# Two layers of causal attention and top-two expert routing over eight sequences

A Trainium2 kernel in raw Bass, and a series of changes to it. Each change is traced through the code, then its result is given.

The kernel runs sixteen runs, one per batch entry and layer, as a software pipeline of 48 steps per run; every engine walks the same `PROGRAM` of steps and picks its work by fixed step offsets. Scores are matmuls over bf16 parts of queries and keys, and two extra rows carry each row's negated maximum against rows of ones, so PSUM holds the score already shifted for the scalar engine's exponentials. The tensor engine rotates through three PSUM banks read mainly by the vector engine (`mx_full`, `mx_read`) and four read mainly by the scalar engine (`st_full`, `st_read`). Pool prepares constants, masks diagonal probabilities, and scatters and gathers token rows for the experts, while the sync engine moves weights, tokens and query and key parts through DRAM. Counting semaphores order all of it, and raw attention weights borrow `otok` and `attn` before those buffers are needed.

## The inputs

The reference program's inputs, by name, type and shape:

~~~text
L0_attn_x: float32 [8, 1024, 256]
L0_attn_Wq: float32 [256, 256]
L0_attn_Wk: float32 [256, 256]
L0_attn_Wv: float32 [256, 256]
L0_attn_Wo: float32 [256, 256]
L0_ffn_W_gate: float32 [256, 8]
L0_ffn_b_gate: float32 [8]
L0_ffn_W1: float32 [8, 256, 256]
L0_ffn_b1: float32 [8, 256]
L0_ffn_W2: float32 [8, 256, 256]
L0_ffn_b2: float32 [8, 256]
L1_attn_Wq: float32 [256, 256]
L1_attn_Wk: float32 [256, 256]
L1_attn_Wv: float32 [256, 256]
L1_attn_Wo: float32 [256, 256]
L1_attn_bo: float32 [256]
L1_ffn_We: float32 [8, 256, 256]
L1_ffn_be: float32 [8, 256]
L1_ffn_Wg: float32 [256, 8]
L1_ffn_bg: float32 [8]
~~~

## The kernel

This version passes the check below. Parts that the changes do not touch are left out, as marked.

~~~python
from contextlib import ExitStack
import concourse.bass as bass
from concourse import mybir
F32 = mybir.dt.float32
BF16 = mybir.dt.bfloat16
I32 = mybir.dt.int32
ALU = mybir.AluOpType
ACT = mybir.ActivationFunctionType
AX_X = mybir.AxisListType.X
P = 128
BANK = 512
NB, T, D = 8, 1024, 256
H, DH = 16, 16
E = 8
GR = 16
EPS = 1e-5
TINY = 1e-12
LOWEST = -3.0e38
LAYERS = 2
NT = T // P
KD = D // P
GH = 4
NG = H // GH
HS = 32
VW = DH + 1
VROW = H * VW + HS - VW
CH = T // BANK
HT = NT // CH
NP = 2 * KD
STACK = 6 * DH
MROWS = 2
SROWS = STACK + MROWS
BLOCKS = ((0, 3), (0, 2), (0, 1)), ((0, 3), (1, 3), (2, 3))
NR = NB * LAYERS
def layer(q):
    return q % (2 * LAYERS) // 2
def batch(q):
    return q // (2 * LAYERS) * 2 + q % 2
NSETS = CH * NG
UNITS = [(n, k) for n in range(NSETS) for k in range((n // NG + 1) * HT)]
NU = len(UNITS)
FIRST = [min(u for u in range(NU) if UNITS[u][0] == n) for n in range(NSETS)]
LAST = [max(u for u in range(NU) if UNITS[u][0] == n) for n in range(NSETS)]
def pieces_of(n):
    c = n // NG
    return [(j, t, a, min(a + BANK, (t + 1) * P)) for a in range(0, (c + 1) * BANK, BANK)
            for j in range(GH) for t in range(c * HT, (c + 1) * HT)]
PIECES = [(n, k) for n in range(NSETS) for k in range(len(pieces_of(n)))]
PER_STEP = len(PIECES) // NU
MAX0 = -10
TURN = [MAX0 + (max(i for i, (m, _) in enumerate(PIECES) if m == n) + 1) // PER_STEP for n in range(NSETS)]
assert len(PIECES) == PER_STEP * NU and all(a + 1 < b for a, b in zip(TURN, FIRST))
NTILE = 2 * T // P + E - 1
SLOTS = NTILE * P
XRING, WRING, YRING, GRING = 2, 3, 2, 8
W_OUT, W_BIAS, W_ALL = KD * D, 2 * KD * D, 2 * KD * D + KD
NPICK = 2 * NT
STATS = {0: (-46, -45), 1: (-40, -39)}
DEVIATIONS = {0: -44, 1: -38}
NORMALISE = {0: (-43, -42), 1: (-37, -36)}
XT = {(0, 0): -41, (0, 1): -40, (1, 0): -35, (1, 1): -34}
VALUES = (-39, -38, -37, -36, -33, -32, -31, -30)
GATES = -29
GATE_PLACES = [0, 2, 3] + list(range(8, 19)) + list(range(24, 36))
GATE_ROWS = GATES + 5
SCATTER = tuple(-21 + a // 2 for a in range(NPICK))
PROJ = {(0, 0): -28, (0, 1): -26, (0, 2): -20, (0, 3): -18, (1, 0): -12, (1, 1): -10, (1, 2): -4, (1, 3): -2}
LOAD_Q = (-19, -15, -8, 0, 4, 8, 12, 16)
LOAD_K = (-19, -15, -8, 0, -6, 1, 24, 32)
TILE0 = -11
GATHER = tuple(38 + a // 2 for a in range(NPICK))
COMBINE = tuple(a + 3 for a in GATHER)
OT = (17, 49)
Y = (21, 29, 50, 51)
STORE = (46, 52)
LOAD_X = (-48, -42)
END = max(STORE) + 1
PACK0, ATTENTION1, ORDER, PACK1 = -40, 1, (-35, 10), 4
BEGIN = min(STATS[0])
def run_at(g, d):
    q, rest = divmod(g - d, NU)
    return q if rest == 0 and 0 <= q < NR else None
def at_step(g, steps):
    keys = steps.items() if isinstance(steps, dict) else enumerate(steps)
    return [(k, run_at(g, d)) for k, d in keys if run_at(g, d) is not None]
def unit(g):
    q, u = divmod(g, NU)
    return (q, u) if 0 <= q < NR else None
def maxima_at(g):
    q, s = divmod(g - MAX0, NU)
    return [(q, *PIECES[s * PER_STEP + m]) for m in range(PER_STEP)] if 0 <= q < NR else []
def tile_turned(g, later=0):
    q, s = divmod(g - later - TILE0, NU)
    return (q, s // 2) if 0 <= q < NR and s % 2 == 0 and s // 2 < NTILE else None
def tile_hidden(g):
    tile = tile_turned(g, 1)
    return tile if tile and layer(tile[0]) == 0 else None
def tile_out(g, later=0):
    for stage, of in ((1, 1), (2, 0)):
        tile = tile_turned(g, stage + later)
        if tile and layer(tile[0]) == of:
            return tile
    return None
def set_ended(g):
    return [(q, n) for n, q in at_step(g, [u + 2 for u in LAST])]
def unit_cols(u):
    n, k = UNITS[u]
    c = n // NG
    a = max(c * BANK, k * P)
    return a, (c + 1) * BANK - a
def is_diag(u):
    n, k = UNITS[u]
    return k >= n // NG * HT
DIAG_NO = {u: n for n, u in enumerate(u for u in range(NU) if is_diag(u))}
NDIAG = len(DIAG_NO)
MXRING, STRING = 3, 4
# ... lines 117 to 154 left out
MX, ST = uses()
def attention_moe_kernel(nc, A, out):
    ctx = ExitStack()
    with ctx:
        def sb(name, shape, dt=F32):
            return ctx.enter_context(nc.sbuf_tensor(name, shape, dt))
        def sem(name):
            return ctx.enter_context(nc.semaphore(name))
# ... lines 163 to 174 left out
        xn = sb("xn", [P, NT, D])
        xnT = sb("xnT", [P, KD, T])
        parts = sb("parts", [P, KD, 2, 3, BANK], BF16)
        rest = sb("rest", [P, 2, BANK])
        k_first = sb("k_first", [P, NG, GH, BANK], BF16)
        k_second = sb("k_second", [P, 2, GH, BANK], BF16)
        qs = sb("qs", [P, NG, GH, BANK], BF16)
        v = sb("v", [P, 2, NT, VROW])
        probs = sb("probs", [P, 2, GH, BANK])
        oraw = sb("oraw", [P, BANK])
        otok = sb("otok", [P, HT, D])
        attn = sb("attn", [P, KD, BANK])
        wqk_raw = [m[:].rearrange("p a b -> p (a b)").rearrange("p (m k n) -> p m k n", m=2, k=KD) for m in (otok, attn)]
        gateT = sb("gateT", [GR, 2, T])
        mask = sb("mask", [P, P], BF16)
        ident = sb("ident", [P, P])
        identb = sb("identb", [P, P], BF16)
        osum = sb("osum", [P, 2, HT, GH])
        stats = sb("stats", [P, NT, 6])
        mv = sb("mv", [P, NT, 2])
        rstd = sb("rstd", [P, NT])
        half = sb("half", [P, NT])
        rmax = sb("rmax", [P, 2, GH * HT])
        rmax0 = sb("rmax0", [P, GH * HT])
        scratch = sb("scratch", [P, 1])
        mparts = sb("mparts", [P, MROWS * GH * HT], BF16)
        mT = sb("mT", [MROWS * GH * HT, P], BF16)
# ... lines 202 to 228 left out
        qk_dram = nc.dram_tensor("qk_parts", (2, CH, NG, 2, 3, DH * GH, BANK), BF16, kind="Internal").ap()
        w_dram = [nc.dram_tensor(f"w_tiles{l}", (E * P, n), F32, kind="Internal").ap()
                  for l, n in enumerate((W_ALL, KD * D))]
        xg_dram = [nc.dram_tensor(f"x_slots{c}", (SLOTS, D), F32, kind="Internal").ap() for c in range(2)]
        y_dram = [nc.dram_tensor(f"y_slots{c}", (SLOTS, D), F32, kind="Internal").ap() for c in range(2)]
        def bank(name):
            return ctx.enter_context(nc.psum_tensor(name, [P, BANK], F32))
# ... lines 236 to 282 left out
        PROGRAM = range(BEGIN, NR * NU + END - NU)
        def apart(eng):
            eng.sem_inc(waits_passed, 1)
        def need(eng, s, n):
            if n > 0:
                eng.wait_ge(s, n)
        def mx_done(*key):
            return MX[key] + 1
        def st_done(*key):
            return ST[key] + 1
        def own_chain(eng, s):
            count = [0]
            def link(ins):
                count[0] += 1
                ins.then_inc(s, 1)
                eng.wait_ge(s, count[0])
            return link
        def parts_no(q, c, n):
            return (q * CH + c) * NP + n
        def tile_no_of(q, t):
            return q * NTILE + t
        @block.sync
        def _(sp):
            def load(dst, src, s):
                sp.dma_start(dst, src).then_inc(s, 16)
            def load_attention(l):
                load(wqk_raw[l][:, 0], A["wk"][l].rearrange("(k p) n -> p k n", p=P), w_attn[l])
# ... lines 310 to 314 left out
            def x_rows(q, c):
                return x[:, q % 2, c * HT:(c + 1) * HT]
            def load_x(q, c):
                sp.dma_start(x_rows(q, c),
                             A["x"][batch(q)].rearrange("(c t p) d -> c p t d", p=P, c=CH)[c]).then_inc(x_loaded[q % 2][c], 16)
            def store_x(q, c):
                sp.wait_ge(mx_read, mx_done("y", q, 2 * c + 1))
                sp.wait_ge(combined, q * NPICK + (c + 1) * NPICK // CH)
                sp.dma_start(out[batch(q)].rearrange("(c t p) d -> c p t d", p=P, c=CH)[c],
                             x_rows(q, c)).then_inc(x_stored[q % 2][c], 16)
            def store_parts(q, c, tile):
                for m in range(2):
                    sp.wait_ge(parts_ready, parts_no(q, c, 2 * tile + m) + 1)
                    for half_tile in range(2):
                        rows = slice(half_tile * DH * GH, (half_tile + 1) * DH * GH)
                        sp.dma_start(qk_dram[q % 2, c, 2 * tile + half_tile, m].rearrange("a p t -> p a t"),
                                     parts[rows, tile, m]).then_inc(qk_stored[tile], 16)
            def load_stack(q, n, m, buf, s):
                c, g = n // NG, n % NG
                sp.wait_ge(qk_stored[g // 2], (q * CH + c + 1) * 64)
                src = qk_dram[q % 2, c, g, m].rearrange("a (d h) t -> (a d) (h t)", h=GH)
                row = 0
                for a, b in BLOCKS[m]:
                    rows = (b - a) * DH
                    sp.dma_start(buf[row:row + rows].rearrange("p h t -> p (h t)"),
                                 src[a * DH:b * DH]).then_inc(s, 16)
                    row += rows
            def scores_done(q, n):
                if q >= 0:
                    sp.wait_ge(st_read, st_done("unit", q, LAST[n], GH - 1))
            def load_q(q, n):
                scores_done(*((q, n - NG) if n >= NG else (q - 1, n + NG)))
                load_stack(q, n, 1, qs[:, n % NG], q_loaded[n % NG])
# ... lines 348 to 354 left out
            def load_maxima(q, n):
                sp.wait_ge(mx_read, mx_done("turn", q, n))
                for a in range(MROWS):
                    row = qs[STACK + a:STACK + a + 1, n % NG].rearrange("p h (n q) -> p (h n) q", q=P)
                    sp.dma_start(row, mT[a * GH * HT:(a + 1) * GH * HT, :]).then_inc(mrow_loaded, 16)
            def load_tokens(q, t):
                m = tile_no_of(q, t)
                if t == 0:
                    sp.wait_ge(scattered, (q + 1) * NPICK * 16)
                if m >= XRING:
                    sp.wait_ge(st_full, st_done("tokens", *divmod(m - XRING, NTILE)))
                sp.dma_start(xg[:, m % XRING], xg_dram[q % 2][t * P:(t + 1) * P]).then_inc(xg_loaded[m % XRING], 16)
            def load_weights(q, t):
                m = tile_no_of(q, t)
                l = layer(q)
                if t == 0:
                    sp.wait_ge(experts_ready, q + 1)
                    sp.wait_ge(w_packed[l], 16 * (3 if l == 0 else 1) * E)
                if m >= WRING:
                    sp.wait_ge(st_full, st_done("out", *divmod(m - WRING, NTILE)))
                width = W_ALL if l == 0 else KD * D
                e = sp.value_load(expert[0:1, q % 2, t:t + 1], min_val=0, max_val=E - 1)
                sp.dma_start(wt[:, m % WRING, 0:width], w_dram[l][bass.ds(e * P, P)]).then_inc(wt_loaded[m % WRING], 16)
            def store_tile(q, t):
                m = tile_no_of(q, t)
                sp.wait_ge(st_read, st_done("out", q, t))
                sp.dma_start(y_dram[q % 2][t * P:(t + 1) * P], ys[:, m % YRING]).then_inc(y_stored[m % YRING], 16)
            def step(g):
                if tile_out(g, 1):
                    store_tile(*tile_out(g, 1))
                if tile_turned(g, -2):
                    load_tokens(*tile_turned(g, -2))
                if tile_turned(g, -1):
                    load_weights(*tile_turned(g, -1))
                for n, q in at_step(g - 1, TURN):
                    load_maxima(q, n)
                for (c, n), q in at_step(g - 2, PROJ):
                    if n % 2:
                        store_parts(q, c, n // 2)
                for n, q in at_step(g, LOAD_Q):
                    load_q(q, n)
                for n, q in at_step(g, LOAD_K):
                    load_k(q, n)
                for c, q in at_step(g, STORE):
                    if layer(q) == LAYERS - 1:
                        store_x(q, c)
                for c, q in at_step(g, LOAD_X):
                    if q >= 2 and layer(q) == 0:
                        sp.wait_ge(x_stored[q % 2][c], 16 * (batch(q) // 2))
                        load_x(q, c)
            for c in range(CH):
                load_x(0, c)
            load_attention(0)
            for c in range(CH):
                load_x(1, c)
            sp.wait_ge(cleared, 1)
            for c in range(2):
                sp.dma_start(xg_dram[c].rearrange("(p r) d -> p r d", p=P),
                             ys[:, 0].unsqueeze(1).broadcast_to([P, NTILE, D])).then_inc(slots_clear, 16)
            for g in PROGRAM:
                step(g)
            for c in range(CH):
                for b in range(2):
                    sp.wait_ge(x_stored[b][c], 16 * (NB // 2))
        @block.gpsimd
        def _(pool):
            link = own_chain(pool, pool_done)
            def deviations(q, c):
                ts = slice(c * HT, (c + 1) * HT)
                pool.wait_ge(stat_ready, q * CH + c + 1)
                link(pool.tensor_scalar(rstd[:, ts], mv[:, ts, 1], EPS, None, ALU.add))
                pool.tensor_tensor(rstd[:, ts], rstd[:, ts], half[:, 0:HT], ALU.pow).then_inc(rstd_ready, 1)
            def scatter(q, a):
                if a == 0:
                    pool.wait_ge(slots_clear, 2 * 16)
                    pool.wait_ge(slots_ready, q + 1)
                pool.indirect_dma_start(
                    out=xg_dram[q % 2], out_offset=bass.IndirectOffsetOnAxis(ap=slot[:, q % 2, a:a + 1], axis=0),
                    in_=xn[:, a // 2], in_offset=None).then_inc(scattered, 16)
            def gather(q, a):
                m = q * NPICK + a
                if a == 0:
                    for n in range(YRING):
                        last = max(i for i in range(tile_no_of(q + 1, 0)) if i % YRING == n)
                        pool.wait_ge(y_stored[n], 16 * (last // YRING + 1))
                need(pool, combined, m - GRING + 1)
                pool.indirect_dma_start(
# ... lines 442 to 444 left out
            def causal(q, u):
                pool.wait_ge(st_read, st_done("unit", q, u, GH - 1))
                tri = probs[:, u % 2, :, 0:P]
                pool.affine_select(out=tri, in_=tri, compare_op=ALU.is_ge, fill=0.0, base=0,
                                   pattern=[[0, GH], [1, P]], channel_multiplier=-1).then_inc(masked, 1)
            def low_parts(q, c, n):
                pool.wait_ge(mid_ready, parts_no(q, c, n) + 1)
                m = 2 if n % 2 == 0 else 0
                pool.tensor_tensor(parts[:, n // 2, n % 2, m], rest[:, n % 2], parts[:, n // 2, n % 2, 1],
                                   ALU.subtract).then_inc(parts_ready, 1)
            def step(g):
                for c, q in at_step(g, DEVIATIONS):
                    deviations(q, c)
                if unit(g) and is_diag(unit(g)[1]):
                    causal(*unit(g))
                for (c, n), q in at_step(g - 1, PROJ):
                    low_parts(q, c, n)
                for a, q in at_step(g, SCATTER):
                    scatter(q, a)
                for a, q in at_step(g, GATHER):
                    gather(q, a)
            pool.memset(half[:], -0.5)
            pool.memset(ys[:, 0], 0.0).then_inc(cleared, 1)
            for m in (ident, identb):
                link(pool.memset(m[:], 0.0))
            link(pool.affine_select(out=ident[:], in_=ident[:], compare_op=ALU.not_equal, fill=1.0, base=0,
                                    pattern=[[-1, P]], channel_multiplier=1))
            pool.affine_select(out=identb[:], in_=identb[:], compare_op=ALU.not_equal, fill=1.0, base=0,
                               pattern=[[-1, P]], channel_multiplier=1).then_inc(consts, 1)
            for b in range(2):
                pool.memset(v[:, b, :, H * VW:VROW], 0.0)
                sums_col = v[:, b, :, 0:H * VW].rearrange("p t (h d) -> p t h d", d=VW)[:, :, :, DH:VW]
                pool.memset(sums_col, 1.0)
            for m in (mask, gate, earlier, before):
                link(pool.memset(m[:], 0.0))
            pool.affine_select(out=mask[:], in_=mask[:], compare_op=ALU.is_ge, fill=LOWEST, base=0,
                               pattern=[[-1, P]], channel_multiplier=1)
            pool.affine_select(out=earlier[:], in_=earlier[:], compare_op=ALU.is_ge, fill=1.0, base=0,
                               pattern=[[-1, E], [1, E]], channel_multiplier=0)
            pool.affine_select(out=before[:], in_=before[:], compare_op=ALU.is_ge, fill=1.0, base=0,
                               pattern=[[-1, P]], channel_multiplier=1)
            pool.memset(ones[:], 1.0)
            pool.iota(steps[:], pattern=[[0, E], [P, NT]], base=0, channel_multiplier=0,
                      allow_small_or_imprecise_dtypes=True)
            pool.iota(tile_no[:], pattern=[[1, NTILE], [0, E]], base=0, channel_multiplier=0,
                      allow_small_or_imprecise_dtypes=True)
            link(pool.memset(gate[:, :, E:E + 1], 1.0))
            pool.sem_inc(consts, 1)
            for g in PROGRAM:
                step(g)
                if g == DEVIATIONS[1]:
                    pool.wait_ge(rstd_ready, CH)
                    link(pool.memset(k_first[STACK:P], 1.0))
                    pool.memset(k_second[STACK:P], 1.0).then_inc(k_ones, 1)
                    pool.wait_ge(k_ones, 1)
        @block.scalar
        def _(act):
            load = lambda dst, src, s: act.dma_start(dst, src).then_inc(s, 16)
            def pack_expert(l, e):
                rows = slice(e * P, (e + 1) * P)
# ... lines 505 to 519 left out
            def full(*key):
                act.wait_ge(st_full, ST[key] + 1)
                return pst[ST[key] % STRING]
            def exponentials(q, u, j):
                w = unit_cols(u)[1]
                if j == 0:
                    need(act, probs_used, q * NU + u - 1)
                ps = full("unit", q, u, j)
                act.activation(probs[:, u % 2, j, 0:w], ps[:, 0:w], ACT.Exp, scale=DH ** -0.5).then_inc(st_read, 1)
            def take_tokens(q, t):
                m = tile_no_of(q, t)
                ps = full("tokens", q, t)
                act.activation(xgT[:, m % 2].rearrange("p k q -> p (k q)"), ps[:, 0:KD * P],
                               ACT.Copy).then_inc(st_read, 1)
# ... lines 534 to 541 left out
            def take_result(q, t):
                m = tile_no_of(q, t)
                if m >= YRING:
                    act.wait_ge(y_stored[m % YRING], 16 * (m // YRING))
                ps = full("out", q, t)
                act.activation(ys[:, m % YRING], ps[:, 0:D], ACT.Copy).then_inc(st_read, 1)
            def take_set(q, n):
                act.wait_ge(probs_used, q * NU + LAST[n] + 1)
                if (q, n) != (0, 0):
                    last = divmod(q * NSETS + n - 1, NSETS)
                    act.wait_ge(mx_full, mx_done("set", *last))
                act.activation(oraw[:], po[:], ACT.Copy).then_inc(o_read, 1)
            def take_x(q, c, k):
                ps = full("xT", q, c, k)
                act.activation(xnT[:, k, c * BANK:(c + 1) * BANK], ps[:], ACT.Copy).then_inc(st_read, 1)
            def high_parts(q, c, n):
                need(act, qk_stored[n // 2], (q * CH + c) * 64)
                act.wait_ge(mx_full, mx_done("proj", q, c, n))
                m = 0 if n % 2 == 0 else 2
                act.activation(parts[:, n // 2, n % 2, m], pmx[MX["proj", q, c, n] % MXRING][:],
                               ACT.Copy).then_inc(hi_ready, 1)
            def middle_parts(q, c, n):
                act.wait_ge(mx_read, mx_done("proj", q, c, n))
                act.activation(parts[:, n // 2, n % 2, 1], rest[:, n % 2], ACT.Copy).then_inc(mid_ready, 1)
            def take_values(q, t):
                if q == 0 and t == 0:
                    act.wait_ge(consts, 2)
                if q >= 2 and t == 0:
                    act.wait_ge(probs_used, (q - 1) * NU)
# ... lines 571 to 576 left out
            def take_output(q, c, k):
                if (q, c) != (0, 0):
                    last = divmod(q * CH + c - 1, CH)
                    act.wait_ge(mx_full, mx_done("y", last[0], 2 * last[1] + 1))
                ps = full("oT", q, c, k)
                act.activation(attn[:, k], ps[:], ACT.Copy).then_inc(st_read, 1)
            def step(g):
                if tile_turned(g):
                    take_tokens(*tile_turned(g))
                if unit(g):
                    exponentials(*unit(g), 0)
                for q, n in set_ended(g):
                    take_set(q, n)
                if tile_hidden(g):
                    take_hidden(*tile_hidden(g))
                if unit(g):
                    exponentials(*unit(g), 1)
                for (c, n), q in at_step(g - 1, PROJ):
                    middle_parts(q, c, n)
                for (c, k), q in at_step(g, XT):
                    take_x(q, c, k)
                for (c, n), q in at_step(g, PROJ):
                    high_parts(q, c, n)
                for t, q in at_step(g, VALUES):
                    take_values(q, t)
                if unit(g):
                    exponentials(*unit(g), 2)
                if tile_out(g):
                    take_result(*tile_out(g))
                if unit(g):
                    exponentials(*unit(g), 3)
                for _, q in at_step(g, [GATES + 1]):
                    if layer(q) == 1:
                        act.wait_ge(logits_ready, q // 4 * 2 + q % 2 + 1)
                        act.activation(graw[:], gs[:], ACT.Exp).then_inc(gexp_ready, 1)
                for c, q in at_step(g, OT):
                    for k in range(KD):
                        take_output(q, c, k)
            act.wait_ge(consts, 1)
            act.activation(scratch[:], half[:, 0:1], ACT.Exp)
            for g in PROGRAM:
# ... lines 618 to 625 left out
        def _(dve):
            link = own_chain(dve, dve_done)
            def full(*key):
                dve.wait_ge(mx_full, MX[key] + 1)
                return pmx[MX[key] % MXRING]
            def statistics(q, c, half_chunk):
                ts = range(c * HT + half_chunk * 2, c * HT + half_chunk * 2 + 2)
                if half_chunk == 0:
# ... lines 634 to 637 left out
                    else:
                        dve.wait_ge(mx_read, mx_done("y", q - 2, 2 * CH - 1))
                for t in ts:
                    ins = dve.bn_stats(stats[:, t], x[:, q % 2, t])
# ... lines 642 to 648 left out
                    dve.wait_ge(rstd_ready, q * CH + c + 1)
                    if q >= 1 and c == 0:
                        dve.wait_ge(scattered, q * NPICK * 16)
                for t in range(c * HT + half_chunk * 2, c * HT + half_chunk * 2 + 2):
                    dve.tensor_scalar(xn[:, t], x[:, q % 2, t], mv[:, t, 0:1], rstd[:, t:t + 1], ALU.subtract,
                                      ALU.mult).then_inc(xn_ready, 1)
            def maximum(q, n, k):
                j, t, a, b = pieces_of(n)[k]
                col = j * HT + t % HT
                if k == 0 and q * NSETS + n >= 2:
                    dve.wait_ge(msplit_ready, q * NSETS + n - 1)
                src = full("max", q, n, k)[:, 0:b - a]
                dst = rmax0[:, col:col + 1] if b < (t + 1) * P else rmax[:, n % 2, col:col + 1]
                dve.tensor_reduce(dst, src, AX_X, ALU.max).then_inc(mx_read, 1)
            def gates(q, part):
                l = layer(q)
                tile_e = lambda a: a[:].unsqueeze(2).broadcast_to([P, NT, E])
                value, picked = gs[:], gate[:, :, 0:E]
                other = value.unsqueeze(2).broadcast_to([P, NT, E, E])
                own = value.unsqueeze(3).broadcast_to([P, NT, E, E])
                if part == 0:
                    if q == 0:
                        dve.wait_ge(consts, 2)
                    dve.wait_ge(st_read, st_done("v", q, NT - 1))
                    dve.wait_ge(w_attn[l], 96)
                    link(dve.tensor_tensor(value, graw[:], bg[l][:].unsqueeze(1).broadcast_to([P, NT, E]), ALU.add))
# ... lines 675 to 709 left out
                elif part == 14:
                    dve.wait_ge(mx_read, mx_done("pos", q))
                    link(dve.tensor_tensor(over[:], place[:, NT].unsqueeze(2).broadcast_to([P, E, NT]), steps[:],
                                           ALU.is_gt))
# ... lines 714 to 728 left out
                elif part == 20:
                    with nc.allow_low_precision(reason="whole numbers below 4096"):
                        dve.tensor_reduce(slot[:, q % 2], sel[:].rearrange("p t k e -> p (t k) e"), AX_X,
                                          ALU.add).then_inc(slots_ready, 1)
                elif part == 21:
                    link(dve.tensor_tensor(tcmp[:], base[:].unsqueeze(1).broadcast_to([P, NTILE, E]), tile_no[:],
# ... lines 735 to 745 left out
                elif part == 25:
                    dve.tensor_scalar(expert[:, q % 2, 0:NTILE], tsum[:], -1.0, None, ALU.add).then_inc(experts_ready, 1)
            def attention_output(q, n):
                g, c = n % NG, n // NG
# ... lines 750 to 758 left out
                dve.tensor_tensor(dst.rearrange("p t (h d) -> p t h d", d=DH), src[:, :, :, 0:DH],
                                  total.unsqueeze(3).broadcast_to([P, HT, GH, DH]),
                                  ALU.mult).then_inc(mx_read, 1)
            def add_attention(q, b):
                if b == 2:
                    dve.wait_ge(combined, (q + 1) * NPICK)
                ps = full("y", q, b)
                rows = x[:, q % 2, 2 * b:2 * b + 2].rearrange("p t d -> p (t d)")
                dve.tensor_tensor(rows, ps[:], rows, ALU.add).then_inc(mx_read, 1)
            def combine(q, a):
                m = q * NPICK + a
                dve.wait_ge(gathered[m % GRING], 16 * (m // GRING + 1))
                if a == 0:
                    dve.wait_ge(mx_read, mx_done("y", q, 1))
                if a % 2:
                    dve.wait_ge(combined, m)
                row = x[:, q % 2, a // 2]
                dve.scalar_tensor_tensor(out=row, in0=yk[:, m % GRING], scalar=gpick[:, q % 2, a:a + 1],
                                         in1=row, op0=ALU.mult, op1=ALU.add).then_inc(combined, 1)
            def split_maxima(q, n):
                dve.wait_ge(mx_read, mx_done("max", q, n, len(pieces_of(n)) - 1))
                m = GH * HT
                if n >= NG:
                    link(dve.tensor_tensor(rmax[:, n % 2], rmax[:, n % 2], rmax0[:], ALU.max))
                link(dve.tensor_scalar(mparts[:, 0:m], rmax[:, n % 2], -1.0, None, ALU.mult))
                dve.scalar_tensor_tensor(out=mparts[:, m:2 * m], in0=rmax[:, n % 2], scalar=-1.0, in1=mparts[:, 0:m],
                                         op0=ALU.mult, op1=ALU.subtract).then_inc(msplit_ready, 1)
            def turn_maxima(q, n):
                ps = full("turn", q, n)
                need(dve, mrow_loaded, (q * NSETS + n) * 32)
                dve.tensor_copy(mT[:], ps[:].bitcast(BF16)[0:MROWS * GH * HT, 0:P]).then_inc(mx_read, 1)
            def split_projection(q, c, n):
                p = parts_no(q, c, n)
                dve.wait_ge(hi_ready, p + 1)
                need(dve, parts_ready, p - 1)
                m = 0 if n % 2 == 0 else 2
                dve.tensor_tensor(rest[:, n % 2], pmx[MX["proj", q, c, n] % MXRING][:],
                                  parts[:, n // 2, n % 2, m], ALU.subtract).then_inc(mx_read, 1)
            def take_places(q):
                ps = full("pos", q)
                dve.tensor_copy(place[:].rearrange("p t e -> p (t e)"), ps[:, 0:(NT + 1) * E]).then_inc(mx_read, 1)
                for c in range(CH):
                    ps = full("gateT", q, c)
                    dve.tensor_copy(gateT[:, q % 2, c * BANK:(c + 1) * BANK], ps[0:GR, :]).then_inc(mx_read, 1)
            def step(g):
                work = maxima_at(g)
                for n, q in at_step(g, TURN):
                    split_maxima(q, n)
                for m in range(4):
                    for piece in work[m:m + 1]:
                        maximum(*piece)
                    if m == 1:
                        for c in range(CH):
                            for a, q in at_step(g, STATS[c]):
                                statistics(q, c, a)
                            for a, q in at_step(g, NORMALISE[c]):
                                normalise(q, c, a)
                        for a, q in at_step(g, COMBINE):
                            combine(q, a)
                    for part, place_at in enumerate(GATE_PLACES):
                        for q in [run_at(g, GATES + place_at // 4)]:
                            if q is not None and place_at % 4 == m:
                                gates(q, part)
                    if m == 2:
                        for (c, n), q in at_step(g, PROJ):
                            split_projection(q, c, n)
                        for b, q in at_step(g, Y):
                            add_attention(q, b)
                        for q, n in set_ended(g):
                            attention_output(q, n)
                for n, q in at_step(g, TURN):
                    turn_maxima(q, n)
                for _, q in at_step(g, [GATE_ROWS]):
                    take_places(q)
            def order_weights(l):
                dve.wait_ge(w_attn[l], 96)
                for m in range(2):
                    for k in range(KD):
                        ins = dve.tensor_copy(wqk[l][:, m, k].rearrange("p (g d h) -> p g d h", d=DH, h=GH),
                                              wqk_raw[l][:, m, k].rearrange("p (g h d) -> p g d h", d=DH, h=GH))
                ins.then_inc(wqk_ready, 1)
            for g in PROGRAM:
                if g in ORDER:
                    order_weights(ORDER.index(g))
                step(g)
        @block.tensor
        def _(pe):
            pe.wait_ge(consts, 1)
            def mx(*key):
                need(pe, mx_read, MX[key] - MXRING + 1)
                return pmx[MX[key] % MXRING]
            def st(*key):
                need(pe, st_read, ST[key] - STRING + 1)
                return pst[ST[key] % STRING]
            def scores(q, u, j):
                n, k = UNITS[u]
                a, w = unit_cols(u)
                a %= BANK
                if (q, u, j) == (0, 0, 0):
                    pe.wait_ge(k_ones, 1)
                if j == 0 and k == 0:
                    pe.wait_ge(mrow_loaded, (q * NSETS + n + 1) * 32)
                ps = st("unit", q, u, j)
                keys = k_first[:, n % NG] if k < HT else k_second[:, n % 2]
                pe.matmul(ps[:, 0:w], keys[0:SROWS, j, k % HT * P:(k % HT + 1) * P],
                          qs[0:SROWS, n % NG, j, a:a + w], start=True, stop=True).then_inc(st_full, 1)
            def maxima(q, n, k):
                j, t, a, b = pieces_of(n)[k]
                if (q, n, k) == (0, 0, 0):
                    pe.wait_ge(consts, 2)
                if k == 0:
                    pe.wait_ge(q_loaded[n % NG], (q * CH + n // NG + 1) * 48)
                    if n < NG:
                        pe.wait_ge(k_first_loaded[n], (q + 1) * 48)
                if k == GH * HT:
                    pe.wait_ge(k_second_loaded[n % 2], (2 * q + (n - NG) // 2 + 1) * 48)
                bk = mx("max", q, n, k)
                keys = k_first[:, n % NG] if a == 0 else k_second[:, n % 2]
                diagonal = b == (t + 1) * P
                mm = pe.matmul(bk[:, 0:b - a], qs[0:STACK, n % NG, j, t % HT * P:(t % HT + 1) * P],
                               keys[0:STACK, j, 0:b - a], start=True, stop=not diagonal, skip_group_check=diagonal)
                if diagonal:
                    mm = pe.matmul(bk[:, b - a - P:b - a], identb[:], mask[:], start=False, stop=True,
                                   skip_group_check=True)
                mm.then_inc(mx_full, 1)
            def turn_tokens(q, t):
                m = tile_no_of(q, t)
                pe.wait_ge(xg_loaded[m % XRING], 16 * (m // XRING + 1))
                ps = st("tokens", q, t)
                for k in range(KD):
                    mm = pe.transpose(ps[:, k * P:(k + 1) * P], xg[:, m % XRING, k * P:(k + 1) * P], ident[:])
                mm.then_inc(st_full, 1)
            def hidden(q, t):
                m = tile_no_of(q, t)
                pe.wait_ge(wt_loaded[m % WRING], 16 * (m // WRING + 1))
                pe.wait_ge(st_read, st_done("tokens", q, t))
                ps = st("hidden", q, t)
                for j in range(KD):
                    for k in range(KD):
                        a = k * D + j * P
                        mm = pe.matmul(ps[:, j * P:(j + 1) * P], wt[:, m % WRING, a:a + P], xgT[:, m % 2, k],
                                       start=(k == 0), stop=(k == KD - 1))
                mm.then_inc(st_full, 1)
            def expert_out(q, t):
                m = tile_no_of(q, t)
# ... lines 904 to 910 left out
                for k in range(KD):
                    a = (W_OUT if layer(q) == 0 else 0) + k * D
                    mm = pe.matmul(ps[:, 0:D], src[:, m % 2, k], wt[:, m % WRING, a:a + D],
                                   start=(k == 0), stop=(k == KD - 1))
                mm.then_inc(st_full, 1)
            def attend(q, u):
                n, k = UNITS[u]
# ... lines 918 to 925 left out
                for j in range(GH):
                    col = (GH * g + j) * VW
                    mm = pe.matmul(po[HS * j:HS * (j + 1), BANK - w:BANK], v[:, q % 2, k, col:col + HS],
                                   probs[:, u % 2, j, 0:w], start=(k == 0), stop=(u in LAST))
                mm.then_inc(probs_used, 1)
            def turn(ps, src, k):
                for t in range(HT):
                    mm = pe.transpose(ps[:, t * P:(t + 1) * P], src[:, t, k * P:(k + 1) * P], ident[:])
                mm.then_inc(st_full, 1)
            def turn_maxima(q, n):
                pe.wait_ge(msplit_ready, q * NSETS + n + 1)
                bk = mx("turn", q, n)
                pe.transpose(bk[:].bitcast(BF16)[0:MROWS * GH * HT, 0:P], mparts[:], identb[:]).then_inc(mx_full, 1)
            def turn_set(q, n):
                pe.wait_ge(o_read, q * NSETS + n + 1)
                bk = mx("set", q, n)
                for t in range(HT):
                    mm = pe.transpose(bk[:, t * P:(t + 1) * P], oraw[:, t * P:(t + 1) * P], ident[:])
                mm.then_inc(mx_full, 1)
            def turn_output(q, c):
                pe.wait_ge(mx_read, mx_done("set", q, (c + 1) * NG - 1))
                for k in range(KD):
                    turn(st("oT", q, c, k), otok, k)
            def project_output(q, b):
                c, l = b // 2, layer(q)
                pe.wait_ge(st_read, st_done("oT", q, c, KD - 1))
                pe.wait_ge(mx_read, mx_done("gateT", q, CH - 1))
                ps = mx("y", q, b)
                for t in range(2):
# ... lines 955 to 958 left out
                    for k in range(KD):
                        mm = pe.matmul(ps[:, t * D:(t + 1) * D], attn[:, k, local * P:(local + 1) * P],
                                       wo[l][:, k], start=False, stop=(k == KD - 1), skip_group_check=True)
                mm.then_inc(mx_full, 1)
            def find_places(q):
                pe.wait_ge(picks_ready, q + 1)
# ... lines 965 to 999 left out
            def turn_x(q, c, k):
                pe.wait_ge(xn_ready, q * NT + (c + 1) * HT)
                if q >= 1 and c == 0 and k == 0:
                    pe.wait_ge(mx_full, mx_done("proj", q - 1, CH - 1, NP - 1))
                turn(st("xT", q, c, k), xn[:, c * HT:(c + 1) * HT], k)
            def step(g):
                work = maxima_at(g)
                if tile_turned(g):
                    turn_tokens(*tile_turned(g))
                for j in range(GH):
                    for piece in work[j:j + 1]:
                        maxima(*piece)
                    if j == 2:
                        for (c, k), q in at_step(g, XT):
                            turn_x(q, c, k)
                        for (c, n), q in at_step(g, PROJ):
                            project(q, c, n)
                        for t, q in at_step(g, VALUES):
                            values(q, t)
                        for b, q in at_step(g, Y):
                            project_output(q, b)
                    if j == 3 and tile_out(g):
                        expert_out(*tile_out(g))
                    if unit(g):
                        scores(*unit(g), j)
                    if j == 0 and tile_hidden(g):
                        hidden(*tile_hidden(g))
                    if j == 2:
                        for q, n in set_ended(g):
                            turn_set(q, n)
                for n, q in at_step(g, TURN):
                    turn_maxima(q, n)
                if unit(g - 1):
                    attend(*unit(g - 1))
                for c, q in at_step(g, OT):
                    turn_output(q, c)
                for _, q in at_step(g, [GATE_ROWS]):
                    find_places(q)
                    for c in range(CH):
                        turn_gates(q, c)
            for g in PROGRAM:
                step(g)
def kernel(**inputs):
# ... lines 1043 to 1046 left out
    def biases(expert_bias, out_bias):
        rows = np.zeros((P, D), expert_bias.dtype)
        rows[:E] = expert_bias
        if out_bias is not None:
            rows[E] = out_bias
        return rows
# ... lines 1053 to 1065 left out
    def declare(name, a):
        a = np.ascontiguousarray(a)
        arrays[f"in_{name}"] = a
        return nc.dram_tensor(f"in_{name}", a.shape, mybir.dt.from_np(a.dtype), kind="ExternalInput").ap()
# ... lines 1070 to 1073 left out
    out = nc.dram_tensor("out_0", (NB, T, D), F32, kind="ExternalOutput").ap()
# ... lines 1075 to 1078 left out
~~~

## The check

Each version is built for the chip and then run in the instruction-level simulator with its race detector on. The run must end, and the outputs must be finite and agree with the reference within bounds. A version can fail by a data race (a PSUM bank conflict among them), a semaphore race, a deadlock, NaN or inf, wrong values, a read of memory that it has not written, or a refusal by the build. The simulator fills memory that was never written with NaN and refuses most reads of bytes that still belong to an earlier tile.

## Change 1, to the kernel above

~~~diff
--- before.py
+++ after.py
@@ -184,9 +184,9 @@
         oraw = sb("oraw", [P, BANK])
         otok = sb("otok", [P, HT, D])
         attn = sb("attn", [P, KD, BANK])
-        wqk_raw = [m[:].rearrange("p a b -> p (a b)").rearrange("p (m k n) -> p m k n", m=2, k=KD) for m in (otok, attn)]
+        wqk_raw = [m[:].rearrange("p a b -> p (a b)").rearrange("p (m k n) -> p m k n", m=2, k=KD) for m in (attn, otok)]
         gateT = sb("gateT", [GR, 2, T])
-        mask = sb("mask", [P, P], BF16)
+        mask = sb("mask", [P, BANK], BF16)
         ident = sb("ident", [P, P])
         identb = sb("identb", [P, P], BF16)
         osum = sb("osum", [P, 2, HT, GH])
@@ -477,7 +477,8 @@
                 pool.memset(sums_col, 1.0)
             for m in (mask, gate, earlier, before):
                 link(pool.memset(m[:], 0.0))
-            pool.affine_select(out=mask[:], in_=mask[:], compare_op=ALU.is_ge, fill=LOWEST, base=0,
+            tri = mask[:, BANK - P:BANK]
+            pool.affine_select(out=tri, in_=tri, compare_op=ALU.is_ge, fill=LOWEST, base=0,
                                pattern=[[-1, P]], channel_multiplier=1)
             pool.affine_select(out=earlier[:], in_=earlier[:], compare_op=ALU.is_ge, fill=1.0, base=0,
                                pattern=[[-1, E], [1, E]], channel_multiplier=0)
@@ -658,8 +659,15 @@
                 if k == 0 and q * NSETS + n >= 2:
                     dve.wait_ge(msplit_ready, q * NSETS + n - 1)
                 src = full("max", q, n, k)[:, 0:b - a]
-                dst = rmax0[:, col:col + 1] if b < (t + 1) * P else rmax[:, n % 2, col:col + 1]
-                dve.tensor_reduce(dst, src, AX_X, ALU.max).then_inc(mx_read, 1)
+                if b < (t + 1) * P:
+                    dve.tensor_reduce(rmax0[:, col:col + 1], src, AX_X, ALU.max).then_inc(mx_read, 1)
+                else:
+                    if a:
+                        dve.wait_ge(mx_read, mx_done("max", q, n, k - GH * HT))
+                    dve.tensor_tensor_reduce(
+                        out=src, in0=src, in1=mask[:, BANK - (b - a):BANK], op0=ALU.add,
+                        op1=ALU.max, scale=1.0, scalar=rmax0[:, col:col + 1] if a else LOWEST,
+                        accum_out=rmax[:, n % 2, col:col + 1]).then_inc(mx_read, 1)
             def gates(q, part):
                 l = layer(q)
                 tile_e = lambda a: a[:].unsqueeze(2).broadcast_to([P, NT, E])
@@ -778,8 +786,6 @@
             def split_maxima(q, n):
                 dve.wait_ge(mx_read, mx_done("max", q, n, len(pieces_of(n)) - 1))
                 m = GH * HT
-                if n >= NG:
-                    link(dve.tensor_tensor(rmax[:, n % 2], rmax[:, n % 2], rmax0[:], ALU.max))
                 link(dve.tensor_scalar(mparts[:, 0:m], rmax[:, n % 2], -1.0, None, ALU.mult))
                 dve.scalar_tensor_tensor(out=mparts[:, m:2 * m], in0=rmax[:, n % 2], scalar=-1.0, in1=mparts[:, 0:m],
                                          op0=ALU.mult, op1=ALU.subtract).then_inc(msplit_ready, 1)
@@ -864,8 +870,6 @@
                           qs[0:SROWS, n % NG, j, a:a + w], start=True, stop=True).then_inc(st_full, 1)
             def maxima(q, n, k):
                 j, t, a, b = pieces_of(n)[k]
-                if (q, n, k) == (0, 0, 0):
-                    pe.wait_ge(consts, 2)
                 if k == 0:
                     pe.wait_ge(q_loaded[n % NG], (q * CH + n // NG + 1) * 48)
                     if n < NG:
@@ -874,13 +878,8 @@
                     pe.wait_ge(k_second_loaded[n % 2], (2 * q + (n - NG) // 2 + 1) * 48)
                 bk = mx("max", q, n, k)
                 keys = k_first[:, n % NG] if a == 0 else k_second[:, n % 2]
-                diagonal = b == (t + 1) * P
-                mm = pe.matmul(bk[:, 0:b - a], qs[0:STACK, n % NG, j, t % HT * P:(t % HT + 1) * P],
-                               keys[0:STACK, j, 0:b - a], start=True, stop=not diagonal, skip_group_check=diagonal)
-                if diagonal:
-                    mm = pe.matmul(bk[:, b - a - P:b - a], identb[:], mask[:], start=False, stop=True,
-                                   skip_group_check=True)
-                mm.then_inc(mx_full, 1)
+                pe.matmul(bk[:, 0:b - a], qs[0:STACK, n % NG, j, t % HT * P:(t % HT + 1) * P],
+                          keys[0:STACK, j, 0:b - a], start=True, stop=True).then_inc(mx_full, 1)
             def turn_tokens(q, t):
                 m = tile_no_of(q, t)
                 pe.wait_ge(xg_loaded[m % XRING], 16 * (m // XRING + 1))
~~~

The change moves the causal mask from a second matmul in the tensor engine's `maxima` into a vector `tensor_tensor_reduce` seeded from `rmax0`, and swaps the buffers behind `wqk_raw`. Two things are to be checked: whether `mask` is complete before the vector engine first reads it, and whether `otok` keeps the second layer's raw weights until `order_weights(1)` has read them.

On Pool, the `affine_select` on `tri` precedes `link(pool.memset(gate[:, :, E:E + 1], 1.0))`, which waits for its own completion, and then `pool.sem_inc(consts, 1)`, the second increment. By the Trainium skill, "GPSIMD Engine Reference", a core starts an instruction after finishing its share of the one before, and completion takes all eight cores, so the linked memset covers the select. The vector engine passes `dve.wait_ge(consts, 2)` in `gates` part 0 at step -29 and first reads `mask` at `MAX0` = -10. `mask` is complete.

`wqk_raw[1]` is now `otok`, which `order_weights(1)` copies at step 10, once `w_attn[1]` reaches 96. `set_ended` yields set 0 at `LAST[0] + 2` = 5, and the multiply closing `attention_output(0, 0)` writes the `otok` that `turn_output` transposes at step 17. The vector engine's wait on `w_attn[1]` stands five steps after that write; `gates` waits on `w_attn[0]` in runs 0 and 1. The multiply is therefore unordered against the DMAs filling the same bytes: weights and attention output overwrite each other, a data race on `otok`.

Verdict: it fails with a data race.

Result: the version failed with a data race.

~~~text
RaceCondition: Single-core race (core 0)
WRITE(otok) without proper synchronization with prior op WRITE(otok) that updates w_attn1 to 16, but this WRITE only waited on w_attn1 >= 0. The prior op is SDMA packets on HWDGE queue of Activation (qActDynamicHW) engines 0,1,2,3,4,5,6,7,8,9,10,11,12,13,14,15 (#24 on engine 0).
Prior Instruction I-13420 : ACT DMACopy out=[dt.float32@otok_set:[[1024, 128], [256, 2], [1, 256]]] in=[dt.float32@in_wk1_set:[[256, 128], [32768, 2], [1, 256]]] queue=qActDynamicHW mode=Copy oob_is_err=True cce_op=AluOpType.bypass single_packet=False ant_dge_precooked=True  update:S[w_attn1]+=16
[cut]
~~~

## Change 2, to the kernel above

~~~diff
--- before.py
+++ after.py
@@ -864,8 +864,6 @@
                           qs[0:SROWS, n % NG, j, a:a + w], start=True, stop=True).then_inc(st_full, 1)
             def maxima(q, n, k):
                 j, t, a, b = pieces_of(n)[k]
-                if (q, n, k) == (0, 0, 0):
-                    pe.wait_ge(consts, 2)
                 if k == 0:
                     pe.wait_ge(q_loaded[n % NG], (q * CH + n // NG + 1) * 48)
                     if n < NG:
~~~

The change removes the tensor engine's wait for `consts` to reach 2 before its first `maxima` matmul. Two things are to be checked: whether other waits already passed by the tensor engine order the Pool's writes of `mask` before that matmul, and whether the columns of ones in `v` are likewise ordered before `attend` reads them.

Pool writes `mask` in its prologue, then issues `link(pool.memset(gate[:, :, E:E + 1], 1.0))` and waits on `pool_done` before entering `PROGRAM`. By the Trainium skill, "GPSIMD Engine Reference", each core takes its instructions in order and completion needs all eight, so that wait covers the `affine_select` on `mask`. Only afterwards does `low_parts` raise `parts_ready`. `store_parts(0, 0, 0)` waits for it and raises `qk_stored[0]` by four DMAs of 16, to 64. `load_q(0, 0)` waits for that 64 and raises `q_loaded[0]` by three DMAs, to 48. `maxima(0, 0, 0)` waits `q_loaded[0]` >= 48 before its first matmul, so `mask` is finished by a chain the tensor engine still passes.

The columns of ones come from `pool.memset(sums_col, 1.0)`, issued before the memset of `mask` in the same prologue, so the same `pool_done` wait covers them. `attend(*unit(g - 1))` first runs at step 1, and the tensor engine passed the `q_loaded[0]` wait at step -10. Those columns are ordered too.

Verdict: it passes the check.

Result: the version passed the check.

## Change 3, on top of change 2

~~~diff
--- before.py
+++ after.py
@@ -186,7 +186,7 @@
         attn = sb("attn", [P, KD, BANK])
         wqk_raw = [m[:].rearrange("p a b -> p (a b)").rearrange("p (m k n) -> p m k n", m=2, k=KD) for m in (otok, attn)]
         gateT = sb("gateT", [GR, 2, T])
-        mask = sb("mask", [P, P], BF16)
+        mask = sb("mask", [P, BANK], BF16)
         ident = sb("ident", [P, P])
         identb = sb("identb", [P, P], BF16)
         osum = sb("osum", [P, 2, HT, GH])
@@ -477,7 +477,8 @@
                 pool.memset(sums_col, 1.0)
             for m in (mask, gate, earlier, before):
                 link(pool.memset(m[:], 0.0))
-            pool.affine_select(out=mask[:], in_=mask[:], compare_op=ALU.is_ge, fill=LOWEST, base=0,
+            tri = mask[:, BANK - P:BANK]
+            pool.affine_select(out=tri, in_=tri, compare_op=ALU.is_ge, fill=LOWEST, base=0,
                                pattern=[[-1, P]], channel_multiplier=1)
             pool.affine_select(out=earlier[:], in_=earlier[:], compare_op=ALU.is_ge, fill=1.0, base=0,
                                pattern=[[-1, E], [1, E]], channel_multiplier=0)
@@ -658,8 +659,15 @@
                 if k == 0 and q * NSETS + n >= 2:
                     dve.wait_ge(msplit_ready, q * NSETS + n - 1)
                 src = full("max", q, n, k)[:, 0:b - a]
-                dst = rmax0[:, col:col + 1] if b < (t + 1) * P else rmax[:, n % 2, col:col + 1]
-                dve.tensor_reduce(dst, src, AX_X, ALU.max).then_inc(mx_read, 1)
+                if b < (t + 1) * P:
+                    dve.tensor_reduce(rmax0[:, col:col + 1], src, AX_X, ALU.max).then_inc(mx_read, 1)
+                else:
+                    if a:
+                        dve.wait_ge(mx_read, mx_done("max", q, n, k - GH * HT))
+                    dve.tensor_tensor_reduce(
+                        out=src, in0=src, in1=mask[:, BANK - (b - a):BANK], op0=ALU.add,
+                        op1=ALU.max, scale=1.0, scalar=rmax0[:, col:col + 1] if a else LOWEST,
+                        accum_out=rmax[:, n % 2, col:col + 1]).then_inc(mx_read, 1)
             def gates(q, part):
                 l = layer(q)
                 tile_e = lambda a: a[:].unsqueeze(2).broadcast_to([P, NT, E])
@@ -778,8 +786,6 @@
             def split_maxima(q, n):
                 dve.wait_ge(mx_read, mx_done("max", q, n, len(pieces_of(n)) - 1))
                 m = GH * HT
-                if n >= NG:
-                    link(dve.tensor_tensor(rmax[:, n % 2], rmax[:, n % 2], rmax0[:], ALU.max))
                 link(dve.tensor_scalar(mparts[:, 0:m], rmax[:, n % 2], -1.0, None, ALU.mult))
                 dve.scalar_tensor_tensor(out=mparts[:, m:2 * m], in0=rmax[:, n % 2], scalar=-1.0, in1=mparts[:, 0:m],
                                          op0=ALU.mult, op1=ALU.subtract).then_inc(msplit_ready, 1)
@@ -872,13 +878,8 @@
                     pe.wait_ge(k_second_loaded[n % 2], (2 * q + (n - NG) // 2 + 1) * 48)
                 bk = mx("max", q, n, k)
                 keys = k_first[:, n % NG] if a == 0 else k_second[:, n % 2]
-                diagonal = b == (t + 1) * P
-                mm = pe.matmul(bk[:, 0:b - a], qs[0:STACK, n % NG, j, t % HT * P:(t % HT + 1) * P],
-                               keys[0:STACK, j, 0:b - a], start=True, stop=not diagonal, skip_group_check=diagonal)
-                if diagonal:
-                    mm = pe.matmul(bk[:, b - a - P:b - a], identb[:], mask[:], start=False, stop=True,
-                                   skip_group_check=True)
-                mm.then_inc(mx_full, 1)
+                pe.matmul(bk[:, 0:b - a], qs[0:STACK, n % NG, j, t % HT * P:(t % HT + 1) * P],
+                          keys[0:STACK, j, 0:b - a], start=True, stop=True).then_inc(mx_full, 1)
             def turn_tokens(q, t):
                 m = tile_no_of(q, t)
                 pe.wait_ge(xg_loaded[m % XRING], 16 * (m // XRING + 1))
~~~

The change drops the mask matmul from the tensor engine's `maxima`, and has the vector engine add a widened `mask` and fold in `rmax0` with one `tensor_tensor_reduce`. Two things are to be checked: whether the `rmax0` column used as the scalar belongs to the same rows and is already written, and whether `mask` is complete before the vector engine's first read of it.

For a set from `NG` on, `pieces_of` lists sixteen pieces with a = 0 and then sixteen with a = 512, both in the same order of j and t. Piece k and piece `k - GH * HT` thus share j and t, and so `col`. The earlier one has b = 512, below `(t + 1) * P` of at least 640, so its `tensor_reduce` fills `rmax0[:, col:col + 1]` and raises `mx_read`. The later one waits for `mx_done("max", q, n, k - GH * HT)` before using that column. The next set's pieces follow `split_maxima(q, n)`, which waits for piece 31, so no column is refilled early. The seed is the right one, already written.

`mask` is zeroed over 512 columns and its last 128 get `LOWEST` above the diagonal. The slice `mask[:, BANK - (b - a):BANK]` puts those 128 on the piece's last block, the diagonal one. The linked memset of `gate` follows in Pool's queue before `consts` reaches 2, and the vector engine waits for 2 in `gates` at step -29, nineteen steps before its first `maximum`.

Verdict: it passes the check.

Result: the version passed the check.

## Change 4, to the kernel above

~~~diff
--- before.py
+++ after.py
@@ -874,13 +874,8 @@
                     pe.wait_ge(k_second_loaded[n % 2], (2 * q + (n - NG) // 2 + 1) * 48)
                 bk = mx("max", q, n, k)
                 keys = k_first[:, n % NG] if a == 0 else k_second[:, n % 2]
-                diagonal = b == (t + 1) * P
-                mm = pe.matmul(bk[:, 0:b - a], qs[0:STACK, n % NG, j, t % HT * P:(t % HT + 1) * P],
-                               keys[0:STACK, j, 0:b - a], start=True, stop=not diagonal, skip_group_check=diagonal)
-                if diagonal:
-                    mm = pe.matmul(bk[:, b - a - P:b - a], identb[:], mask[:], start=False, stop=True,
-                                   skip_group_check=True)
-                mm.then_inc(mx_full, 1)
+                pe.matmul(bk[:, 0:b - a], qs[0:STACK, n % NG, j, t % HT * P:(t % HT + 1) * P],
+                          keys[0:STACK, j, 0:b - a], start=True, stop=True).then_inc(mx_full, 1)
             def turn_tokens(q, t):
                 m = tile_no_of(q, t)
                 pe.wait_ge(xg_loaded[m % XRING], 16 * (m // XRING + 1))
~~~

The change removes the matmul that adds `mask` to diagonal pieces, so `maximum` reduces unmasked scores. Two things are to be checked: whether a maximum that may come from a masked key stays near enough to each row's kept scores for their exponentials and sum to remain usable, and whether every piece still raises `mx_full` exactly once.

A diagonal piece spans keys up to `(t + 1) * P`, so its maximum m may come from one of at most 127 later keys. It still bounds every kept score of the row from above, and for sets from `NG` on `split_maxima` merges `rmax0`, so both chunks are bounded. Kept exponentials are at most 1, rounding aside. m reaches every key of the row through the same two `qs` rows, and the ones column of `v` sums the same `probs`, so m cancels in the quotient. `causal` zeroes the masked keys themselves. A kept sum falls below `TINY` only if m exceeds all kept scores by about 4 * 27.6 = 110, since the scale is a quarter. Scores of sixteen products of unit terms, for which that scale is made, spread by 4. The sums remain usable.

Each piece is now one matmul with `start=True, stop=True` and its own `.then_inc(mx_full, 1)`; before, only the last matmul of a piece carried it. That is still one increment per piece, 192 per run, matching `full("max", q, n, k)`. `start=True` overwrites the columns read, so no old bank data is added.

Verdict: it passes the check.

Result: the version passed the check.

## Change 5, on top of change 4

~~~diff
--- before.py
+++ after.py
@@ -186,7 +186,7 @@
         attn = sb("attn", [P, KD, BANK])
         wqk_raw = [m[:].rearrange("p a b -> p (a b)").rearrange("p (m k n) -> p m k n", m=2, k=KD) for m in (otok, attn)]
         gateT = sb("gateT", [GR, 2, T])
-        mask = sb("mask", [P, P], BF16)
+        mask = sb("mask", [P, BANK], BF16)
         ident = sb("ident", [P, P])
         identb = sb("identb", [P, P], BF16)
         osum = sb("osum", [P, 2, HT, GH])
@@ -477,7 +477,8 @@
                 pool.memset(sums_col, 1.0)
             for m in (mask, gate, earlier, before):
                 link(pool.memset(m[:], 0.0))
-            pool.affine_select(out=mask[:], in_=mask[:], compare_op=ALU.is_ge, fill=LOWEST, base=0,
+            tri = mask[:, BANK - P:BANK]
+            pool.affine_select(out=tri, in_=tri, compare_op=ALU.is_ge, fill=LOWEST, base=0,
                                pattern=[[-1, P]], channel_multiplier=1)
             pool.affine_select(out=earlier[:], in_=earlier[:], compare_op=ALU.is_ge, fill=1.0, base=0,
                                pattern=[[-1, E], [1, E]], channel_multiplier=0)
@@ -778,8 +779,6 @@
             def split_maxima(q, n):
                 dve.wait_ge(mx_read, mx_done("max", q, n, len(pieces_of(n)) - 1))
                 m = GH * HT
-                if n >= NG:
-                    link(dve.tensor_tensor(rmax[:, n % 2], rmax[:, n % 2], rmax0[:], ALU.max))
                 link(dve.tensor_scalar(mparts[:, 0:m], rmax[:, n % 2], -1.0, None, ALU.mult))
                 dve.scalar_tensor_tensor(out=mparts[:, m:2 * m], in0=rmax[:, n % 2], scalar=-1.0, in1=mparts[:, 0:m],
                                          op0=ALU.mult, op1=ALU.subtract).then_inc(msplit_ready, 1)
@@ -864,8 +863,6 @@
                           qs[0:SROWS, n % NG, j, a:a + w], start=True, stop=True).then_inc(st_full, 1)
             def maxima(q, n, k):
                 j, t, a, b = pieces_of(n)[k]
-                if (q, n, k) == (0, 0, 0):
-                    pe.wait_ge(consts, 2)
                 if k == 0:
                     pe.wait_ge(q_loaded[n % NG], (q * CH + n // NG + 1) * 48)
                     if n < NG:
~~~

The change widens `mask`, removes the merge of `rmax0` into `rmax` from `split_maxima`, and removes the tensor engine's wait for `consts` to reach 2. Two things are to be checked: whether every constant the tensor engine reads is still ordered after the Pool's writes, and whether `rmax` alone gives a usable row maximum for sets whose keys span both chunks.

`ident` is finished by a linked `affine_select`, and the select on `identb` itself raises `consts`, so the tensor engine's opening `pe.wait_ge(consts, 1)` covers both. `mask` is not read by `maxima` in the version it starts from. `find_places` runs at `GATE_ROWS` = -24, ahead of `maxima` at -10, so the removed wait never ordered its constants; it waits on `picks_ready`. `attend` reads the ones and the zeroed tail of `v` from step 1. `maxima(0, 0, 0)` waits `q_loaded[0]` >= 48, which follows `qk_stored[0]` >= 64, which follows `parts_ready`, raised by `low_parts` after Pool's linked prologue. The constants stay ordered.

For n >= 4 the sixteen pieces with a = 512 write every column of `rmax[:, n % 2]`, over keys 512 to the end of the row's block; `rmax0` is left unread. The value is an offset that enters all eight units of the set through the same `qs` rows and divides out with the ones column of `v`. First-chunk scores would have to exceed it by about 4 * 88 = 352 to overflow; sixteen products of unit terms spread by 4. `rmax` alone serves.

Verdict: it passes the check.

Result: the version passed the check.
